# A change to a kernel

A Trainium2 kernel in Tile for eight cores. Each change is traced through the code before it is run; then its result is given, and at the end why.

## The inputs

From the reference program:

~~~python
kernel_name = 'mk_adaln_ffn_d1_seqx_r2_c54201'
_drawn_inputs = setup_float32
def setup_float32(seed: int=0):
    np.random.seed(seed)
    _w = jnp.asarray
    def _rec_inputs():
        import jax
        import jax.numpy as jnp
        _rk = jax.random.key(0)
        x = -0.000125 + 0.9999 * jax.random.normal(jax.random.fold_in(_rk, 1), (8, 512, 1024), jnp.float32)
        _lenS = 512 - jax.random.randint(jax.random.fold_in(_rk, 7), (8,), 0, max(1, 512 // 4) + 1, jnp.int32)
        _lenS2 = 512 - jax.random.randint(jax.random.fold_in(_rk, 8), (8,), 0, max(1, 512 // 4) + 1, jnp.int32)
        cond_2048 = 0.000782532 + 0.100527 * jax.random.normal(jax.random.fold_in(_rk, 11), (8, 1024), jnp.float32)
        return (x, cond_2048)
    x, cond_2048 = _rec_inputs()
    def _L0_cond_setup():
        import jax, jax.numpy as jnp
        import numpy as np
        key = jax.random.key(0)
        k1, k2, k3 = jax.random.split(key, 3)
        B, L, D, K = (4, 2048, 1024, 4)
        x = jax.random.normal(k1, (B, L, D), dtype=jnp.float32)
        w = jax.random.normal(k2, (K, 1, D), dtype=jnp.float32) * 0.1
        b = jax.random.normal(k3, (D,), dtype=jnp.float32) * 0.1
        return {'x': x, 'w': w, 'b': b}
    _L0_cond_all = _L0_cond_setup()
    _L0_cond_in = {k: v for k, v in _L0_cond_all.items() if k in ('b',)}
    del _L0_cond_all
    def _L0_ffn_setup():
        import jax, jax.numpy as jnp
        import numpy as np
        B, S, H, E = (2, 2048, 1024, 8)
        key = jax.random.key(0)
        k1, k2, k3 = jax.random.split(key, 3)
        x = jax.random.normal(k1, (B, S, H), dtype=jnp.float32)
        w_router = jax.random.normal(k2, (E, H), dtype=jnp.float32) * (1.0 / np.sqrt(H))
        w_experts = jax.random.normal(k3, (E, H, H), dtype=jnp.float32) * (1.0 / np.sqrt(H))
        return {'x': x, 'w_router': w_router, 'w_experts': w_experts}
    _L0_ffn_all = _L0_ffn_setup()
    _L0_ffn_in = {k: v for k, v in _L0_ffn_all.items() if k in ('w_router', 'w_experts')}
    del _L0_ffn_all
    return {'x': x, 'cond_2048': cond_2048, 'L0_cond_b': _L0_cond_in['b'], 'L0_ffn_w_router': _L0_ffn_in['w_router'], 'L0_ffn_w_experts': _L0_ffn_in['w_experts']}
def setup_float32(seed=0):
    import zlib
    import numpy as np
    out = dict(_drawn_inputs(seed))
    spreads = {}
    factors = {}
    for name, (base, spread) in spreads.items():
        noise = np.random.default_rng([zlib.crc32(name.encode()), seed]).standard_normal(out[name].shape)
        drawn = base * np.exp(spread * noise) if base else spread * noise
        out[name] = jnp.asarray(drawn.astype(out[name].dtype))
    for name, factor in factors.items():
        out[name] = (out[name] * factor).astype(out[name].dtype)
    return out
def setup_inputs():
    return {k: jnp.asarray(v).astype(jnp.bfloat16) for k, v in setup_float32(0).items()}
~~~

## The kernel

This version passes the check below.

~~~python
from concourse import mybir
import concourse.bass as bass
import numpy as np
import ml_dtypes
from concourse.libnrt import PhysicalAddress, logical_to_physical_core_id
from concourse.kernels.custom_comms.operand import get_peer_info
bf = mybir.dt.bfloat16
f32 = mybir.dt.float32
i32 = mybir.dt.int32
ALU = mybir.AluOpType
AX = mybir.AxisListType
ALL = [list(range(8))]
NQ, S = 2, 3
ROW = 1026
def input_shard_spec():
    return {}
def _pa(logical):
    return PhysicalAddress.from_phys(logical_to_physical_core_id(logical, 0, trn_type="TRN2"))
def _peer(a, b):
    i = get_peer_info(a, b)
    return i.peer_pid, i.peer_routing_id, i.peer_dma_mask
def kernel(tc, ins, outs):
    nc = tc.nc
    x = ins["x"][:].flatten_outer_dims()
    w = ins["cond_2048"][:]
    b = ins["L0_cond_b"][:]
    wr = ins["L0_ffn_w_router"][:]
    W = ins["L0_ffn_w_experts"][:].flatten_outer_dims()
    out = outs[0][:].flatten_outer_dims()
    V, A, T, G = nc.vector, nc.scalar, nc.tensor, nc.gpsimd
    bfc = np.zeros((128, 640), dtype=ml_dtypes.bfloat16)
    bfc[:, 0:128] = np.eye(128)
    bfc[:, 128:256] = 1.0
    bfc[:, 256:384] = np.triu(np.ones((128, 128)), 1) - 1.0
    bfc[:, 384:512] = np.arange(128)[None, :]
    bfc[:, 512:576] = np.tile(np.eye(64), (2, 1))
    for j in range(2):
        o = 576 + 16 * j
        for pr in range(4):
            bfc[2 * pr + 1 - j, o + pr] = 1.0
        for e in range(8):
            bfc[8 + e, o + 4 + e] = 1.0
        if j == 0:
            bfc[16, o + 12] = 1.0
    bfc_d = nc.inline_tensor(bfc)
    fc = np.zeros((128, 336), dtype=np.float32)
    fc[:, 0:8] = 8 - np.arange(8)
    fc[:, 8:16] = 1.0
    fc[:, 16:24] = 0.0
    fc[:, 24:32] = np.arange(8)
    fc[:, 32:40] = 128.0 * S
    fc[:, 32] = 128.0 * (S - 1)
    fc[:, 40:48] = 128.0
    fc[:, 40] = 0.0
    fc[:, 48:48 + S] = 128.0 * np.arange(S)
    fc[:, 48] = -1.0
    fc[:, 52:52 + S] = 128.0 * (np.arange(S) - 1)
    fc[:, 56] = np.arange(128) + 1
    fc[:, 57:65] = np.arange(8)
    fc[:, 65] = 7 * S
    fc[:, 66:73] = np.arange(7) * S + 2
    for r in range(8):
        for q in range(NQ):
            for ch in range(2):
                o = 80 + 32 * ch + 2 * (r * NQ + q)
                fc[:, o] = 128.0 * (r * 4 + ch * NQ + q)
                fc[:, o + 1] = 128.0 * (r * NQ + q)
    fc[:, 144:272] = 1.0
    fc[:, 144:272:16] = 0.0
    fc[:, 272:304] = 1.0
    fc_d = nc.inline_tensor(fc)
    pc = np.zeros((8, 16), dtype=np.float32)
    pc[:, 0:8] = np.eye(8)
    pc[:, 8:8 + S] = (8 - np.arange(8))[:, None] * 8192.0 + 128.0 * np.arange(S)[None, :]
    pc_d = nc.inline_tensor(pc)
    pid = nc.partition_id()
    pidg = G.partition_id()
    ET = mybir.EngineType
    from contextlib import ExitStack
    def some(gen, n):
        for _ in range(n):
            if next(gen, "end") == "end":
                return
            yield
    def run(*gens):
        gens = list(gens)
        while gens:
            for g in list(gens):
                if next(g, "end") == "end":
                    gens.remove(g)
    with ExitStack() as es:
        pool = es.enter_context(tc.sbuf_pool(name="sb", bufs=1))
        rot = es.enter_context(tc.sbuf_pool(name="rot", bufs=2))
        rg = es.enter_context(tc.sbuf_pool(name="rg", bufs=3))
        pp = es.enter_context(tc.psum_pool(name="ps", bufs=2))
        pt = es.enter_context(tc.psum_pool(name="pt", bufs=2))
        pl = es.enter_context(tc.psum_pool(name="pl", bufs=1))
        fes = es.enter_context(ExitStack())
        front = fes.enter_context(tc.sbuf_pool(name="front", bufs=1))
        es.enter_context(tc.manual_schedule(engines={ET.PE, ET.Activation, ET.DVE, ET.Pool, ET.SP}))
        E = [pool.tile([128, 8, NQ], f32, name="E%d" % ch) for ch in range(2)]
        y_all = [nc.dram_tensor("y_all%d" % ch, [8, NQ, 128, 1024], bf) for ch in range(2)]
        recv = [pool.tile([128, 7 * S + 1, 1024], bf, name="recv0"), pool.tile([128, 7 * S + 1, 1024], bf, name="recv1")]
        recvi = pool.tile([128, 2, 7 * S + 1], i32, name="recvi")
        resi = [pool.tile([128, S], i32, name="resi%d" % ch) for ch in range(2)]
        res = [pool.tile([128, S, 1024], bf, name="res%d" % ch) for ch in range(2)]
        ces = es.enter_context(ExitStack())
        cc = ces.enter_context(tc.collective(replica_groups=ALL, shared_outs=[E[0][:], E[1][:], y_all[0][:], y_all[1][:], recv[0][:], recv[1][:], recvi[:]], sems=12))
        WT = pool.tile([128, 2, 8, 1024], bf, name="WT")
        Wn = [pool.tile([128, 8, 1024], bf, name="Wn%d" % i) for i in range(2)]
        wb = Wn[1][0:17, 0, :]
        cb = pool.tile([128, 640], bf, name="cb")
        nc.scalar.dma_start(out=wb[0:8, :], in_=w)
        nc.sync.dma_start(out=cb[:], in_=bfc_d[:])
        G.dma_start(out=wb[16:17, :], in_=b.unsqueeze(0))
        nc.scalar.dma_start(out=wb[8:16, :], in_=wr)
        ident, ones, ltri, iota, id64 = cb[:, 0:128], cb[:, 128:256], cb[:, 256:384], cb[:, 384:512], cb[:, 512:576]
        flat = recv[1][:].rearrange("p s f -> p (s f)")
        xs = [[WT[:, 1, 2 * a + j, :] for j in range(2)] for a in range(4)]
        x2 = flat[:, 0:8288].rearrange("p (h c) -> p h c", c=518)
        G.memset(x2[:, :, 0:6], 0.0)
        warm = front.tile([128, 128], bf, name="warm")
        V.memset(warm[:], 0.0)
        V.memset(xs[0][1][0:1, :], 0.0)
        for a in range(4):
            nc.sync.dma_start(out=xs[a][0][:], in_=x[bass.ds(pid * 512 + a * 128, 128), :])
            if a == 0:
                nc.sync.dma_start(out=xs[a][1][1:128, :], in_=x[bass.ds(pid * 512, 127), :])
            else:
                nc.sync.dma_start(out=xs[a][1][:], in_=x[bass.ds(pid * 512 + a * 128 - 1, 128), :])
        act0 = front.tile([128, 1], bf, name="act0")
        A.copy(act0[:], warm[:, 0:1])
        cf = pool.tile([128, 336], f32, name="cf")
        nc.scalar.dma_start(out=cf[:], in_=fc_d[:])
        desc, caps, wmask, sid, sid0, pcol = cf[:, 0:8], cf[:, 32:40], cf[:, 40:48], cf[:, 48:48 + S], cf[:, 52:52 + S], cf[:, 56:57]
        nidx, lsrc, smask, sones = cf[:, 57:65], cf[:, 65:73], cf[:, 144:272], cf[:, 272:304]
        cp = pool.tile([128, 16], f32, name="cp")
        nc.scalar.dma_start(out=cp[:], in_=pc_d[bass.ds(pid, 1), :].to_broadcast([128, 16]))
        bb = front.tile([128, 1024], bf, name="bb")
        nc.scalar.dma_start(out=bb[:], in_=b.partition_broadcast(128))
        def load_w(eng, k, row, h):
            eng.dma_start(out=Wn[k][:, h, :], in_=W[bass.ds(row * 1024 + h * 128, 128), :])
        for h in range(5):
            load_w(nc.sync, 0, pid, h)
        wm = pt.tile([128, 8, 128], bf, name="tp")
        for i in range(28):
            T.transpose(wm[:, 0, :], warm[:], warm[:])
        pw = pl.tile([128, 16, 16], f32, name="pm")
        for hg in range(16):
            for j in range(2):
                T.matmul(pw[64 * j:64 * j + 64, hg, 0:13], lhsT=wb[:, hg * 64:(hg + 1) * 64], rhs=cb[0:17, 576 + 16 * j:576 + 16 * j + 13],
                         start=True, stop=True)
        w2f = front.tile([128, 16, 13], f32, name="w2f")
        V.tensor_copy(w2f[:], pw[:, :, 0:13])
        w2b = front.tile([128, 16, 13], bf, name="w2b")
        V.tensor_copy(w2b[:], pw[:, :, 0:13])
        D = Wn[1][:, 2:7, :].rearrange("p a f -> p (a f)").rearrange("p (h k c) -> p h k c", k=4, c=80)
        Vf = Wn[1][:, 1, :].bitcast(f32).rearrange("p (h k e) -> p h k e", k=4, e=8)
        G.tensor_tensor(Vf, w2f[:, :, 0:4].unsqueeze(3).to_broadcast([128, 16, 4, 8]),
                        w2f[:, :, 4:12].unsqueeze(2).to_broadcast([128, 16, 4, 8]), op=ALU.mult)
        G.tensor_copy(D[:, :, :, 64:72], Vf)
        G.tensor_tensor(D[:, :, :, 72:80], Vf, D[:, :, :, 64:72], op=ALU.subtract)
        for q in range(4):
            (G if q == 3 else V).tensor_tensor(D[:, 4 * q:4 * q + 4, :, 0:64], id64.unsqueeze(1).unsqueeze(1).to_broadcast([128, 4, 4, 64]),
                                               w2b[:, 4 * q:4 * q + 4, 0:4].unsqueeze(3).to_broadcast([128, 4, 4, 64]), op=ALU.mult)
        def put_x(a):
            for g in range(2):
                px = pt.tile([128, 8, 128], bf, name="tp")
                for h in range(8):
                    for j in range(2):
                        hg = g * 8 + h
                        T.transpose(px[64 * j:64 * j + 64, h, :], xs[a][j][:, hg * 64:(hg + 1) * 64], ident)
                A.copy(x2[:, g * 8:g * 8 + 8, 6 + a * 128:6 + (a + 1) * 128], px[:])
        def put_wt(k, buf, fks):
            for fk in fks:
                px = pt.tile([128, 8, 128], bf, name="tp")
                for hk in range(8):
                    T.transpose(px[:, hk, :], Wn[k][:, fk, hk * 128:(hk + 1) * 128], ident)
                dst = WT[:, bass.ds(buf, 1), :, fk * 128:(fk + 1) * 128].rearrange("p a h f -> p (a h) f") if not isinstance(buf, int) else WT[:, buf, :, fk * 128:(fk + 1) * 128]
                if not isinstance(buf, int) and fk % 2:
                    V.tensor_copy(dst, px[:])
                else:
                    A.copy(dst, px[:])
        cst = pool.tile([128, 8], f32, name="cst")
        def const_logits():
            pc_ = pl.tile([128, 8], f32, name="pm")
            for hg in range(16):
                T.matmul(pc_[:], lhsT=w2b[:, hg, 12:13].to_broadcast([128, 128]), rhs=w2b[:, hg, 4:12], start=(hg == 0), stop=(hg == 15))
            V.tensor_copy(cst[:], pc_[:])
        ls_, ets, parts = {}, {}, [pool.tile([128, NQ, 3, 16], f32, name="parts%d" % ch) for ch in range(2)]
        def top(ch):
            ls = pool.tile([128, NQ, 8], f32, name="ls%d" % ch)
            ls_[ch] = ls
            if ch == 0:
                V.tensor_reduce(ls[:], lgs[:].rearrange("p q (l e) -> p q e l", l=2), axis=AX.X, op=ALU.add)
            else:
                V.tensor_reduce(ls[:], parts[1][:].rearrange("p q k (l e) -> p q e (k l)", l=2), axis=AX.X, op=ALU.add)
            yield
            V.tensor_tensor(ls[:], ls[:], cst[:].unsqueeze(1).to_broadcast([128, NQ, 8]), op=ALU.add)
            yield
            mx = pool.tile([128, NQ], f32, name="mx%d" % ch)
            V.tensor_reduce(mx[:], ls[:], axis=AX.X, op=ALU.max)
            yield
            eq = pool.tile([128, NQ, 8], f32, name="eq%d" % ch)
            V.tensor_tensor(eq[:], ls[:], mx[:].unsqueeze(2).to_broadcast([128, NQ, 8]), op=ALU.is_equal)
            yield
            V.tensor_tensor(eq[:], eq[:], desc.unsqueeze(1).to_broadcast([128, NQ, 8]), op=ALU.mult)
            yield
            et = pool.tile([128, NQ], f32, name="et%d" % ch)
            V.tensor_reduce(et[:], eq[:], axis=AX.X, op=ALU.max)
            ets[ch] = et
            yield
        def send_e(ch):
            cc.remote_dma_broadcast_einops(E[ch][:], ets[ch][:], remote_sem=cc.sems[ch], repeat="R p f -> S p R f")
            cc.wait_inc(cc.sems[ch], 16, acquire=[E[ch][:]])
        def conv(a):
            py = pp.tile([128, 2, 512], f32, name="mm")
            pe = pl.tile([128, 4, 80], f32, name="lg")
            for hg in range(16):
                o = pe[:, hg - 12, :] if hg >= 12 else py[:, hg // 6, (hg % 6) * 80:(hg % 6) * 80 + 80]
                for pr in range(4):
                    T.matmul(o, lhsT=x2[:, hg, a * 128 + 2 * pr:a * 128 + 2 * pr + 128], rhs=D[:, hg, pr, :], start=(pr == 0), stop=(pr == 3))
            return py[:, :, 0:480].rearrange("p b (g c) -> p b g c", c=80), pe
        def logits(ch):
            lg = pl.tile([128, NQ, 16], f32, name="lg")
            for q in range(NQ):
                for hg in range(16):
                    for pr in range(4):
                        o = (ch * NQ + q) * 128 + 2 * pr
                        T.matmul(lg[:, q], lhsT=x2[:, hg, o:o + 128], rhs=D[:, hg, pr, 64:80], start=(hg == 0 and pr == 0), stop=(hg == 15 and pr == 3))
            return lg
        def partial(a, pv):
            py, pe = pv
            t = parts[1]
            V.tensor_reduce(t[:, a % NQ, 0:2, :], py[:, :, :, 64:80].rearrange("p b g k -> p b k g"), axis=AX.X, op=ALU.add)
            V.tensor_reduce(t[:, a % NQ, 2, :], pe[:, :, 64:80].rearrange("p g k -> p k g"), axis=AX.X, op=ALU.add)
        def conv_e(a, pv):
            py, pe = pv
            y = xs[a][1] if a < 2 else res[1][:, a - 2, :]
            V.tensor_tensor(y[:, 768:1024].rearrange("p (g c) -> p g c", c=64), pe[:, :, 0:64], bb[:, 768:1024].rearrange("p (g c) -> p g c", c=64), op=ALU.add)
            V.tensor_tensor(y[:, 0:768].rearrange("p (b g c) -> p b g c", b=2, c=64), py[:, :, :, 0:64],
                            bb[:, 0:768].rearrange("p (b g c) -> p b g c", b=2, c=64), op=ALU.add)
            return y
        def send_y(a, y):
            cc.remote_dma_broadcast_einops(y_all[a // NQ][:, a % NQ], y[:], remote_sem=cc.sems[2 + a], repeat="R p f -> S R p f")
        def wait_y(a):
            cc.wait_inc(cc.sems[2 + a], 16, acquire=[y_all[a // NQ][:, a % NQ]])
        J = 8 * NQ
        held = pool.tile([128, 1], f32, name="held")
        V.memset(held[:], -1.0)
        class Meta:
            def __init__(self, ch):
                self.ch, self.c = ch, 0
                self.regs, self.b, self.n = {}, {}, {}
                self.OHR = pool.tile([128, J, 128], bf, name="OHR")
            def sm(self, n, dt=f32):
                self.c += 1
                return pool.tile([128] + (n if isinstance(n, list) else [n]), dt, name="m%d_%d" % (self.ch, self.c))
            def onehot(self):
                sm = self.sm
                self.Ej = E[self.ch][:].rearrange("p r a -> p (r a)")
                self.OH = OH = sm([8, J], bf)
                V.tensor_tensor(OH[:], self.Ej.unsqueeze(1).to_broadcast([128, 8, J]), desc.unsqueeze(2).to_broadcast([128, 8, J]), op=ALU.is_equal)
            def counts(self):
                sm = self.sm
                OHf = self.OH[:].rearrange("p e j -> p (e j)")
                self.pm = pm = pl.tile([128, 2, 8 * J], f32, name="pm")
                T.matmul(pm[:, 0], lhsT=ones, rhs=OHf, start=True, stop=True)
                T.matmul(pm[:, 1], lhsT=ltri, rhs=OHf, start=True, stop=True)
                self.inc = sm([8, J])
            def scan(self):
                pm = self.pm
                V.tensor_tensor_scan(self.inc[:].rearrange("p e j -> p (e j)"), smask, pm[:, 0], 0.0, op0=ALU.mult, op1=ALU.add)
            def ranks(self):
                sm, OH = self.sm, self.OH
                rk = sm([8, J])
                rkf = rk[:].rearrange("p e j -> p (e j)")
                V.tensor_tensor(rkf, self.inc[:].rearrange("p e j -> p (e j)"), self.pm[:, 1], op=ALU.add)
                yield
                V.tensor_tensor(rkf, rkf, OH[:].rearrange("p e j -> p (e j)"), op=ALU.mult)
                yield
                rkt = sm(J, i32)
                V.tensor_reduce(rkt[:], rk[:].rearrange("p e j -> p j e"), axis=AX.X, op=ALU.max)
                yield
                ri, ki = sm(J, i32), sm(J, i32)
                V.tensor_scalar(out=ri[:], in0=rkt[:], scalar1=127, scalar2=None, op0=ALU.bitwise_and)
                V.tensor_scalar(out=ki[:], in0=rkt[:], scalar1=-128, scalar2=None, op0=ALU.bitwise_and)
                yield
                rb = sm(J, bf)
                V.tensor_copy(rb[:], ri[:])
                Kt = sm(J)
                V.scalar_tensor_tensor(Kt[:], in0=self.Ej, scalar=8192.0, in1=ki[:], op0=ALU.mult, op1=ALU.add)
                self.Kt = Kt
                yield
                OHR = self.OHR
                h = J // 2
                V.tensor_tensor(OHR[:, 0:h], rb[:, 0:h].unsqueeze(2).to_broadcast([128, h, 128]), iota.unsqueeze(1).to_broadcast([128, h, 128]), op=ALU.is_equal)
                self.match(0, 1, cp[:, 8:9])
                yield
                V.tensor_tensor(OHR[:, h:J], rb[:, h:J].unsqueeze(2).to_broadcast([128, h, 128]), iota.unsqueeze(1).to_broadcast([128, h, 128]), op=ALU.is_equal)
                yield
                self.invert(0, 1)
                yield
            def match(self, s0, s1, key):
                n = s1 - s0
                sm = self.sm
                Mt = sm([J, n])
                V.tensor_tensor(Mt[:], self.Kt[:].unsqueeze(2).to_broadcast([128, J, n]), key.unsqueeze(1).to_broadcast([128, J, n]), op=ALU.is_equal)
                R = sm([J, 2, n], bf)
                P = sm([J, n], bf)
                V.tensor_scalar(out=P[:], in0=Mt[:], scalar1=pcol, scalar2=None, op0=ALU.mult)
                o = 80 + 32 * self.ch
                V.tensor_tensor(R[:], Mt[:].unsqueeze(2).to_broadcast([128, J, 2, n]), cf[:, o:o + 2 * J].rearrange("p (j k) -> p j k", k=2).unsqueeze(3).to_broadcast([128, J, 2, n]), op=ALU.mult)
                self.RP = (R, P)
            def invert(self, s0, s1):
                n = s1 - s0
                R, P = self.RP
                inv = pl.tile([128, 2, n], f32, name="pm")
                invf = inv[:].rearrange("p k s -> p (k s)")
                for j in range(J):
                    T.matmul(invf, lhsT=self.OHR[:, j, :], rhs=R[:, j].rearrange("p k s -> p (k s)"), start=(j == 0), stop=False)
                    T.matmul(inv[:], lhsT=self.OHR[:, j, :], rhs=P[:, j].unsqueeze(1).to_broadcast([128, 2, n]), start=False, stop=(j == J - 1))
                gi = self.sm([2, n], i32)
                V.tensor_scalar(out=gi[:], in0=inv[:], scalar1=-1.0, scalar2=0.0, op0=ALU.add, op1=ALU.max)
                si = self.sm(n, i32)
                em = self.sm(n)
                V.tensor_scalar(out=em[:], in0=inv[:, 0], scalar1=0.0, scalar2=8192.0, op0=ALU.is_equal, op1=ALU.mult)
                V.scalar_tensor_tensor(si[:], in0=inv[:, 0], scalar=-1.0, in1=em[:], op0=ALU.add, op1=ALU.add)
                for s in range(s0, s1):
                    V.tensor_copy(resi[self.ch][:, s:s + 1], si[:, s - s0:s - s0 + 1])
                    self.gi[s] = gi[:, :, s - s0:s - s0 + 1]
            gi, si = None, None
            def slots(self):
                sm = self.sm
                self.gi = {}
                m = sm(8, i32)
                V.tensor_scalar(out=m[:], in0=self.inc[:, :, J - 1], scalar1=127.0, scalar2=None, op0=ALU.add)
                yield
                Tn = sm(8, i32)
                V.tensor_scalar(out=Tn[:], in0=m[:], scalar1=-128, scalar2=None, op0=ALU.bitwise_and)
                yield
                fx = sm([S + 1, 8])
                own = fx[:, S, :]
                V.tensor_tensor(own, Tn[:], caps, op=ALU.min)
                yield
                ov = sm(8)
                V.tensor_tensor(ov[:], Tn[:], own, op=ALU.subtract)
                fs = sm([S, 8])
                V.tensor_tensor(fs[:], sid.unsqueeze(2).to_broadcast([128, S, 8]), own.unsqueeze(1).to_broadcast([128, S, 8]), op=ALU.is_ge)
                yield
                oo = sm([2, 8])
                V.tensor_tensor_scan(oo[:, 1], sones[:, 0:8], ov[:], 0.0, op0=ALU.mult, op1=ALU.add)
                fw = sm([S, 8])
                V.tensor_tensor(fw[:], fs[:], wmask.unsqueeze(1).to_broadcast([128, S, 8]), op=ALU.mult)
                yield
                V.tensor_tensor(oo[:, 0], oo[:, 1], ov[:], op=ALU.subtract)
                fi = sm([S, 8])
                V.tensor_tensor_scan(fi[:].rearrange("p s d -> p (s d)"), sones[:, 0:8 * S], fw[:].rearrange("p s d -> p (s d)"), 0.0, op0=ALU.mult, op1=ALU.add)
                yield
                v3 = sm([3, 8])
                V.tensor_copy(v3[:], cf[:, 8:32].rearrange("p (k e) -> p k e", k=3))
                V.tensor_tensor(fx[:, 0:S, :], fi[:], fw[:], op=ALU.subtract)
                V.scalar_tensor_tensor(v3[:, 1], in0=desc, scalar=8192.0, in1=oo[:, 0], op0=ALU.mult, op1=ALU.subtract)
                yield
                V.tensor_scalar(out=fx[:, S - 1, :], in0=fx[:, S - 1, :], scalar1=fi[:, S - 2, 7:8], scalar2=None, op0=ALU.subtract)
                V.tensor_scalar(out=fx[:, S - 2, :], in0=fi[:, S - 2, :], scalar1=-1.0, scalar2=fi[:, S - 1, 7:8], op0=ALU.mult, op1=ALU.add)
                yield
                V.tensor_scalar(out=fx[:, 0:S, 0], in0=sid0, scalar1=fi[:, S - 1, 7:8], scalar2=None, op0=ALU.add)
                V.tensor_tensor(v3[:, 1], v3[:, 1], caps, op=ALU.add)
                yield
                self.fs, self.fx, self.ovt = fs, fx, oo[:, 1, 7:8]
                fm = sm([S + 1, 8])
                V.tensor_tensor(fm[:], fx[:], cp[:, 0:8].unsqueeze(1).to_broadcast([128, S + 1, 8]), op=ALU.mult)
                yield
                g = sm(S + 1)
                V.tensor_reduce(g[:], fm[:], axis=AX.X, op=ALU.add)
                yield
                fr = sm(S)
                V.tensor_scalar(out=fr[:], in0=sid, scalar1=g[:, S:S + 1], scalar2=None, op0=ALU.is_ge)
                M2 = sm([S, 2, 8])
                V.tensor_tensor(M2[:], g[:, 0:S].unsqueeze(2).unsqueeze(3).to_broadcast([128, S, 2, 8]), oo[:].unsqueeze(1).to_broadcast([128, S, 2, 8]), op=ALU.is_ge)
                yield
                M = sm([S, 8])
                V.tensor_tensor(M[:], M2[:, :, 0], M2[:, :, 1], op=ALU.subtract)
                ok = sm(S)
                V.tensor_tensor(ok[:], fr[:], cp[:, 8:8 + S], op=ALU.mult)
                yield
                V.tensor_tensor(M[:], M[:], fr[:].unsqueeze(2).to_broadcast([128, S, 8]), op=ALU.mult)
                V.tensor_tensor(ok[:], cp[:, 8:8 + S], ok[:], op=ALU.subtract)
                yield
                Q = sm([3, S, 8])
                V.tensor_tensor(Q[:], M[:].unsqueeze(1).to_broadcast([128, 3, S, 8]), v3[:].unsqueeze(2).to_broadcast([128, 3, S, 8]), op=ALU.mult)
                yield
                tri = sm([3, S])
                V.tensor_reduce(tri[:], Q[:], axis=AX.X, op=ALU.add)
                yield
                key = sm(S)
                V.tensor_tensor(key[:], g[:, 0:S], tri[:, 0], op=ALU.mult)
                V.tensor_tensor(ok[:], ok[:], tri[:, 1], op=ALU.add)
                yield
                V.tensor_tensor(key[:], key[:], ok[:], op=ALU.add)
                self.key, self.tri = key, tri
                yield
            def rows(self):
                self.match(1, S, self.key[:, 1:S])
                yield
                self.invert(1, S)
                yield
            def weights(self, s):
                sm, tri = self.sm, self.tri
                regs = self.regs[s] = sm(3, i32)
                v, xe = tri[:, 0, s:s + 1], tri[:, 2, s:s + 1]
                ne = sm(1)
                V.tensor_tensor(ne[:], held[:], xe, op=ALU.not_equal)
                d = sm(1)
                V.tensor_tensor(d[:], xe, held[:], op=ALU.subtract)
                V.tensor_copy(regs[:, 0:1], v)
                V.tensor_copy(regs[:, 2:3], xe)
                yield
                V.tensor_tensor(regs[:, 1:2], ne[:], v, op=ALU.mult)
                V.scalar_tensor_tensor(held[:], in0=d[:], scalar=v, in1=held[:], op0=ALU.mult, op1=ALU.add)
                yield
            def listing(self):
                sm = self.sm
                f = sm(8)
                p8 = sm(8)
                V.tensor_copy(f[:], self.fs[:, S - 1, :])
                V.tensor_copy(p8[:], self.fx[:, S - 1, :])
                yield
                V.tensor_copy(f[:, 0:1], self.fs[:, S - 2, 0:1])
                V.tensor_copy(p8[:, 0:1], self.fx[:, S - 2, 0:1])
                yield
                v = sm(8)
                V.tensor_scalar(out=v[:], in0=p8[:], scalar1=self.ovt, scalar2=None, op0=ALU.is_ge)
                yield
                V.tensor_tensor(v[:], v[:], f[:], op=ALU.mult)
                yield
                V.tensor_scalar(out=v[:], in0=v[:], scalar1=-1.0, scalar2=1.0, op0=ALU.mult, op1=ALU.add)
                yield
                c = sm(8)
                V.tensor_tensor_scan(c[:], sones[:, 0:8], v[:], 0.0, op0=ALU.mult, op1=ALU.add)
                vs = sm(8)
                V.tensor_tensor(vs[:], v[:], lsrc, op=ALU.mult)
                yield
                q = sm([8, 8])
                V.tensor_tensor(p8[:], c[:], v[:], op=ALU.subtract)
                yield
                V.tensor_tensor(q[:], nidx.unsqueeze(2).to_broadcast([128, 8, 8]), p8[:].unsqueeze(1).to_broadcast([128, 8, 8]), op=ALU.is_equal)
                yield
                V.tensor_tensor(q[:], q[:], vs[:].unsqueeze(1).to_broadcast([128, 8, 8]), op=ALU.mult)
                yield
                l8 = sm(8)
                V.tensor_reduce(l8[:], q[:], axis=AX.X, op=ALU.add)
                yield
                li = sm(9, i32)
                V.tensor_copy(li[:, 0:8], l8[:])
                V.tensor_tensor(li[:, 8:9], c[:, 7:8], cp[:, 0:1], op=ALU.mult)
                self.li = li
                yield
            def load_regs(self, s):
                r, en = self.regs[s], [ET.PE, ET.Activation, ET.DVE]
                self.b[s] = nc.values_load(r[0:1, 0:1], engines=en, min_val=0, max_val=1)
                self.n[s] = nc.values_load(r[0:1, 1:2], engines=en, min_val=0, max_val=1)
        def gather_x(m, ss):
            for s in ss:
                t = rg.tile([128, 1024], bf, name="xg")
                G.indirect_dma_start(out=t[:], out_offset=None, in_=x, in_offset=bass.IndirectOffsetOnAxis(ap=m.gi[s][:, 0], axis=0))
                m.xg.append(t)
        def gather_y(m, ss):
            for s in ss:
                t = rg.tile([128, 1024], bf, name="yg")
                G.indirect_dma_start(out=t[:], out_offset=None, in_=y_all[m.ch][:].rearrange("r q p f -> (r q p) f"),
                                     in_offset=bass.IndirectOffsetOnAxis(ap=m.gi[s][:, 1], axis=0))
                m.yg.append(t)
        def fetch(m, s):
            e = nc.values_load(m.regs[s][0:1, 2:3], engines=[ET.SP], min_val=0, max_val=7)
            n = nc.values_load(m.regs[s][0:1, 1:2], engines=[ET.SP], min_val=0, max_val=1)
            with tc.If(n == 1):
                for h in range(8):
                    load_w(nc.sync, s % 2, e, h)
        def foreign(m, s):
            m.load_regs(s)
            with tc.If(m.n[s] == 1):
                put_wt(s % 2, m.b[s], range(8))
        def slot_t(m, s):
            px = pt.tile([128, 8, 128], bf, name="tp")
            for hk in range(8):
                T.transpose(px[:, hk, :], m.yg[s][:, hk * 128:(hk + 1) * 128], ident)
            m.yT[s] = rot.tile([128, 8, 128], bf, name="yT")
            A.copy(m.yT[s][:], px[:])
        def slot_m(m, s):
            pm = m.pm_[s] = pp.tile([128, 1024], f32, name="mm")
            fs = [slice(f * 512, (f + 1) * 512) for f in range(2)]
            for f in range(2):
                T.matmul(pm[:, fs[f]], lhsT=ident, rhs=m.xg[s][:, fs[f]], start=True, stop=False)
            rs = res[m.ch][:, s, :]
            for f in range(2):
                for hk in range(8):
                    wt = WT[:, bass.ds(m.b[s], 1), hk, fs[f]].rearrange("p a d -> p (a d)") if s else WT[:, 0, hk, fs[f]]
                    T.matmul(pm[:, fs[f]], lhsT=m.yT[s][:, hk, :], rhs=wt, start=False, stop=(hk == 7))
                A.copy(rs[:, fs[f]], pm[:, fs[f]])
        def send(cc, items, first, also=None):
            for arm in tc.SwitchCoreId([ET.Pool], n=128):
                r = arm.logical % 8
                base = arm.logical - r
                dst = _pa(base)
                if r == 0:
                    if first:
                        cc.wait_entry_barrier(synchronizes=[])
                    tot = sum(bin(_peer(_pa(base + q), dst)[2]).count("1") for q in range(1, 8))
                    if also:
                        also()
                    for ch, s, sem in items:
                        acq = [recv[ch][:, s:7 * S:S, :]]
                        if s == 0:
                            acq.append(recvi[:, ch, 0:7 * S])
                        cc.wait_inc(sem, tot * (len(acq) + (1 if first else 0)), acquire=acq)
                    continue
                pnc, rid, mask = _peer(arm.pa, dst)
                for ch, s, sem in items:
                    if s == 0:
                        cc.remote_dma(recvi[:, ch, (r - 1) * S:r * S], resi[ch][:], remote_sem=sem, pid=pnc, routing_id=rid, dma_engine_mask=mask)
                    n = 2 if first else 1
                    for c in range(n):
                        cs = slice(c * 1024 // n, (c + 1) * 1024 // n)
                        cc.remote_dma(recv[ch][:, (r - 1) * S + s, cs], res[ch][:, s, cs], remote_sem=sem, pid=pnc, routing_id=rid, dma_engine_mask=mask)
                if also:
                    also()
        def put(src, idx):
            ii = G.indirect_dma_start(out=out, out_offset=bass.IndirectOffsetOnAxis(ap=idx, axis=0), in_=src, in_offset=None,
                                      bounds_check=4095, oob_is_err=False)
            tc.add_to_no_dep_group("sc", ii.ins)
            tc.declare_no_dep(ii.ins, group="sc", reason="disjoint rows")
        def scatter(ch, s, rs):
            for r in rs:
                k = (r - 1) * S + s
                if r < 8:
                    put(recv[ch][:, k, :], recvi[:, ch, k:k + 1])
                else:
                    put(res[ch][:, s, :], resi[ch][:, s:s + 1])
        mark = nc.dram_tensor("mark", [1, 8], f32)
        def after(t):
            nc.sync.dma_start(out=mark[:], in_=t)
        def keep(m):
            V.tensor_copy(recv[m.ch][:, 7 * S, :], res[m.ch][:, 1, :])
            V.tensor_copy(recvi[:, m.ch, 7 * S:7 * S + 1], resi[m.ch][:, 1:2])
        def scatter_list(m):
            lidx = pool.tile([128, 8], i32, name="lidx%d" % m.ch)
            cnt = nc.values_load(m.li[0:1, 8:9], engines=[ET.Pool, ET.DVE], min_val=0, max_val=8)
            def go(n):
                if n == 8:
                    return
                with tc.If(cnt > n):
                    k = nc.values_load(m.li[0:1, n:n + 1], engines=[ET.DVE], min_val=0, max_val=7 * S)
                    st = rg.tile([128, 1024], bf, name="st")
                    V.tensor_copy(st[:], recv[m.ch][:, bass.ds(k, 1), :].rearrange("p a f -> p (a f)"))
                    V.tensor_copy(lidx[:, n:n + 1], recvi[:, m.ch, bass.ds(k, 1)])
                    put(st[:], lidx[:, n:n + 1])
                    go(n + 1)
            go(0)
        with ces:
            put_x(0)
            const_logits()
            put_x(1)
            lgs = logits(0)
            run(top(0))
            send_e(0)
            after(ls_[0][0:1, 0, :])
            for h in range(5, 8):
                load_w(nc.sync, 0, pid, h)
            p0 = conv(0)
            y0 = conv_e(0, p0)
            send_y(0, y0)
            p1 = conv(1)
            mA, mB = Meta(0), Meta(1)
            for m in (mA, mB):
                m.xg, m.yg, m.yT, m.pm_ = [], [], {}, {}
            mA.onehot()
            mA.counts()
            y1 = conv_e(1, p1)
            send_y(1, y1)
            mA.scan()
            put_x(2)
            put_x(3)
            p2 = conv(2)
            put_wt(0, 0, [0, 1])
            sA, sB = mA.slots(), mB.slots()
            rA = mA.ranks()
            run(some(rA, 8), some(sA, 10))
            run(rA)
            put_wt(0, 0, [2, 3])
            partial(2, p2)
            y2 = conv_e(2, p2)
            p3 = conv(3)
            put_wt(0, 0, [4, 5, 6, 7])
            partial(3, p3)
            gather_x(mA, [0])
            wait_y(0)
            wait_y(1)
            gather_y(mA, [0])
            run(top(1), some(sA, 6))
            send_e(1)
            y3 = conv_e(3, p3)
            run(sA)
            send_y(2, y2)
            slot_t(mA, 0)
            run(mA.rows())
            gather_x(mA, [1])
            gather_y(mA, [1])
            gather_x(mA, [2])
            gather_y(mA, [2])
            slot_m(mA, 0)
            mB.onehot()
            mB.counts()
            mB.scan()
            rB = mB.ranks()
            run(some(rB, 6), some(sB, 6), mA.weights(1))
            slot_t(mA, 1)
            run(rB)
            after(res[0][0:1, 0, 0:16].bitcast(f32))
            fetch(mA, 1)
            with tc.If(pidg == 0):
                scatter(0, 0, [8])
            send(cc, [(0, 0, cc.sems[6])], True, lambda: send_y(3, y3))
            with tc.If(pidg == 0):
                scatter(0, 0, range(1, 8))
            foreign(mA, 1)
            slot_m(mA, 1)
            wait_y(2)
            wait_y(3)
            gather_x(mB, [0])
            gather_y(mB, [0])
            run(sB)
            run(mB.weights(1))
            run(mA.weights(2))
            run(mB.weights(2))
            after(mB.yg[0][0:1, 0:16].bitcast(f32))
            fetch(mB, 1)
            fetch(mA, 2)
            send(cc, [(0, 1, cc.sems[7])], False)
            with tc.If(pidg == 0):
                scatter(0, 1, range(1, 8))
            slot_t(mB, 0)
            run(mB.rows())
            slot_m(mB, 0)
            gather_x(mB, [1])
            gather_y(mB, [1])
            send(cc, [(1, 0, cc.sems[9])], False)
            with tc.If(pidg == 0):
                scatter(1, 0, range(1, 8))
            slot_t(mB, 1)
            foreign(mB, 1)
            slot_m(mB, 1)
            keep(mA)
            keep(mB)
            run(mA.listing(), mB.listing())
            slot_t(mA, 2)
            foreign(mA, 2)
            fetch(mB, 2)
            gather_x(mB, [2])
            gather_y(mB, [2])
            slot_m(mA, 2)
            send(cc, [(1, 1, cc.sems[10])], False)
            with tc.If(pidg == 0):
                scatter(1, 1, range(1, 8))
                scatter(1, 0, [8])
            slot_t(mB, 2)
            foreign(mB, 2)
            slot_m(mB, 2)
            send(cc, [(0, 2, cc.sems[8]), (1, 2, cc.sems[11])], False)
        scatter_list(mA)
        scatter_list(mB)
~~~

## The check

Each version is built for the chip and then run in the instruction-level simulator with its race detector on. The run must end, and the outputs must be finite and agree with the reference within bounds. A version can fail by a data race, a semaphore race, a deadlock, NaN or inf, wrong values, a read of memory that it has not written, or a refusal by the build. The simulator fills memory that was never written with NaN and refuses most reads of bytes that still belong to an earlier tile. Tile gives a tile its slot at its first write; tiles of one tag take their slots in the order in which the code first writes them, while other ready work may be reordered; a deadlock over slots is found when the kernel is built.

## Change 1, to the kernel above

~~~diff
--- before.py
+++ after.py
@@ -171,9 +171,13 @@
                         hg = g * 8 + h
                         T.transpose(px[64 * j:64 * j + 64, h, :], xs[a][j][:, hg * 64:(hg + 1) * 64], ident)
                 A.copy(x2[:, g * 8:g * 8 + 8, 6 + a * 128:6 + (a + 1) * 128], px[:])
-        def put_wt(k, buf, fks):
+        def keep_warm(px, n):
+            for i in range(n):
+                T.transpose(px[:, 0, :], ident, ident)
+        def put_wt(k, buf, fks, n=0):
             for fk in fks:
                 px = pt.tile([128, 8, 128], bf, name="tp")
+                keep_warm(px, n)
                 for hk in range(8):
                     T.transpose(px[:, hk, :], Wn[k][:, fk, hk * 128:(hk + 1) * 128], ident)
                 dst = WT[:, bass.ds(buf, 1), :, fk * 128:(fk + 1) * 128].rearrange("p a h f -> p (a h) f") if not isinstance(buf, int) else WT[:, buf, :, fk * 128:(fk + 1) * 128]
@@ -234,14 +238,18 @@
             t = parts[1]
             V.tensor_reduce(t[:, a % NQ, 0:2, :], py[:, :, :, 64:80].rearrange("p b g k -> p b k g"), axis=AX.X, op=ALU.add)
             V.tensor_reduce(t[:, a % NQ, 2, :], pe[:, :, 64:80].rearrange("p g k -> p k g"), axis=AX.X, op=ALU.add)
+        def ytile(a):
+            return xs[a][1] if a < 2 else res[1][:, a - 2, :]
+        def conv_e1(a, pv):
+            V.tensor_tensor(ytile(a)[:, 768:1024].rearrange("p (g c) -> p g c", c=64), pv[1][:, :, 0:64], bb[:, 768:1024].rearrange("p (g c) -> p g c", c=64), op=ALU.add)
+        def conv_e2(a, pv):
+            V.tensor_tensor(ytile(a)[:, 0:768].rearrange("p (b g c) -> p b g c", b=2, c=64), pv[0][:, :, :, 0:64],
+                            bb[:, 0:768].rearrange("p (b g c) -> p b g c", b=2, c=64), op=ALU.add)
         def conv_e(a, pv):
-            py, pe = pv
-            y = xs[a][1] if a < 2 else res[1][:, a - 2, :]
-            V.tensor_tensor(y[:, 768:1024].rearrange("p (g c) -> p g c", c=64), pe[:, :, 0:64], bb[:, 768:1024].rearrange("p (g c) -> p g c", c=64), op=ALU.add)
-            V.tensor_tensor(y[:, 0:768].rearrange("p (b g c) -> p b g c", b=2, c=64), py[:, :, :, 0:64],
-                            bb[:, 0:768].rearrange("p (b g c) -> p b g c", b=2, c=64), op=ALU.add)
-            return y
-        def send_y(a, y):
+            conv_e1(a, pv)
+            conv_e2(a, pv)
+        def send_y(a):
+            y = ytile(a)
             cc.remote_dma_broadcast_einops(y_all[a // NQ][:, a % NQ], y[:], remote_sem=cc.sems[2 + a], repeat="R p f -> S R p f")
         def wait_y(a):
             cc.wait_inc(cc.sems[2 + a], 16, acquire=[y_all[a // NQ][:, a % NQ]])
@@ -461,14 +469,17 @@
                 r, en = self.regs[s], [ET.PE, ET.Activation, ET.DVE]
                 self.b[s] = nc.values_load(r[0:1, 0:1], engines=en, min_val=0, max_val=1)
                 self.n[s] = nc.values_load(r[0:1, 1:2], engines=en, min_val=0, max_val=1)
+        XG = [pool.tile([128, 1024], bf, name="xg%d" % i) for i in range(3)]
+        YG = [pool.tile([128, 1024], bf, name="yg%d" % i) for i in range(3)]
+        hold = [[0, 1, 2], [0, 1, 0]]
         def gather_x(m, ss):
             for s in ss:
-                t = rg.tile([128, 1024], bf, name="xg")
+                t = XG[hold[m.ch][s]]
                 G.indirect_dma_start(out=t[:], out_offset=None, in_=x, in_offset=bass.IndirectOffsetOnAxis(ap=m.gi[s][:, 0], axis=0))
                 m.xg.append(t)
         def gather_y(m, ss):
             for s in ss:
-                t = rg.tile([128, 1024], bf, name="yg")
+                t = YG[hold[m.ch][s]]
                 G.indirect_dma_start(out=t[:], out_offset=None, in_=y_all[m.ch][:].rearrange("r q p f -> (r q p) f"),
                                      in_offset=bass.IndirectOffsetOnAxis(ap=m.gi[s][:, 1], axis=0))
                 m.yg.append(t)
@@ -482,8 +493,9 @@
             m.load_regs(s)
             with tc.If(m.n[s] == 1):
                 put_wt(s % 2, m.b[s], range(8))
-        def slot_t(m, s):
+        def slot_t(m, s, n=0):
             px = pt.tile([128, 8, 128], bf, name="tp")
+            keep_warm(px, n)
             for hk in range(8):
                 T.transpose(px[:, hk, :], m.yg[s][:, hk * 128:(hk + 1) * 128], ident)
             m.yT[s] = rot.tile([128, 8, 128], bf, name="yT")
@@ -569,16 +581,16 @@
             for h in range(5, 8):
                 load_w(nc.sync, 0, pid, h)
             p0 = conv(0)
-            y0 = conv_e(0, p0)
-            send_y(0, y0)
+            conv_e(0, p0)
+            send_y(0)
             p1 = conv(1)
             mA, mB = Meta(0), Meta(1)
             for m in (mA, mB):
                 m.xg, m.yg, m.yT, m.pm_ = [], [], {}, {}
             mA.onehot()
             mA.counts()
-            y1 = conv_e(1, p1)
-            send_y(1, y1)
+            conv_e(1, p1)
+            send_y(1)
             mA.scan()
             put_x(2)
             put_x(3)
@@ -590,42 +602,43 @@
             run(rA)
             put_wt(0, 0, [2, 3])
             partial(2, p2)
-            y2 = conv_e(2, p2)
+            conv_e1(2, p2)
             p3 = conv(3)
-            put_wt(0, 0, [4, 5, 6, 7])
+            run(sA)
+            run(mA.rows(), mA.weights(1))
+            put_wt(0, 0, [4, 5, 6, 7], 5)
             partial(3, p3)
+            run(top(1))
+            conv_e2(2, p2)
+            conv_e(3, p3)
             gather_x(mA, [0])
             wait_y(0)
             wait_y(1)
             gather_y(mA, [0])
-            run(top(1), some(sA, 6))
+            gather_x(mA, [1])
             send_e(1)
-            y3 = conv_e(3, p3)
-            run(sA)
-            send_y(2, y2)
-            slot_t(mA, 0)
-            run(mA.rows())
-            gather_x(mA, [1])
             gather_y(mA, [1])
+            send_y(2)
             gather_x(mA, [2])
             gather_y(mA, [2])
+            slot_t(mA, 0, 14)
             slot_m(mA, 0)
             mB.onehot()
             mB.counts()
             mB.scan()
             rB = mB.ranks()
-            run(some(rB, 6), some(sB, 6), mA.weights(1))
+            run(some(rB, 6), some(sB, 6))
             slot_t(mA, 1)
-            run(rB)
             after(res[0][0:1, 0, 0:16].bitcast(f32))
             fetch(mA, 1)
             with tc.If(pidg == 0):
                 scatter(0, 0, [8])
-            send(cc, [(0, 0, cc.sems[6])], True, lambda: send_y(3, y3))
+            send(cc, [(0, 0, cc.sems[6])], True, lambda: send_y(3))
             with tc.If(pidg == 0):
                 scatter(0, 0, range(1, 8))
             foreign(mA, 1)
             slot_m(mA, 1)
+            run(rB)
             wait_y(2)
             wait_y(3)
             gather_x(mB, [0])
@@ -646,19 +659,20 @@
             gather_x(mB, [1])
             gather_y(mB, [1])
             send(cc, [(1, 0, cc.sems[9])], False)
-            with tc.If(pidg == 0):
+            with tc.If(pidg == 0) as cmp:
                 scatter(1, 0, range(1, 8))
+            with cmp.Else():
+                gather_x(mB, [2])
+                gather_y(mB, [2])
             slot_t(mB, 1)
             foreign(mB, 1)
             slot_m(mB, 1)
+            slot_t(mA, 2)
+            foreign(mA, 2)
+            fetch(mB, 2)
             keep(mA)
             keep(mB)
             run(mA.listing(), mB.listing())
-            slot_t(mA, 2)
-            foreign(mA, 2)
-            fetch(mB, 2)
-            gather_x(mB, [2])
-            gather_y(mB, [2])
             slot_m(mA, 2)
             send(cc, [(1, 1, cc.sems[10])], False)
             with tc.If(pidg == 0):
~~~

### Trace

1. Hunks in order.
 - `keep_warm(px, n)` adds n PE transposes into `px[:, 0, :]` (PSUM tag `tp`); `put_wt` gets n.
 - `conv_e` splits into `conv_e1` (reads `pe`, tag `lg`, 1 buffer) and `conv_e2` (reads `py`, tag `mm`, 2 buffers). `ytile` names the destination and `send_y(a)` looks it up.
 - `XG`/`YG`: six fixed `pool` tiles replace the `rg` tags `xg`/`yg`; `hold = [[0,1,2],[0,1,0]]`.
 - `slot_t` gets n.
 - Schedule: `run(sA)`, `mA.rows()` and `mA.weights(1)` move before `put_wt(0,0,[4..7],5)`. `top(1)` and `conv_e2(2)`/`conv_e(3)` come before the gathers, `gather_x(mA,[1])` before `send_e(1)`, `send_y(2)` after `gather_y(mA,[1])`.
 - `run(rB)` moves after `slot_m(mA,1)`.
 - B2 gathers move into an `Else` of `If(pidg == 0)`; `keep` and `listing` move after `fetch(mB,2)`.

2. `keep_warm`: `px` is [128, 8, 128] bf16, 2048 bytes, one bank. In, identity and output are bf16, `ident` being a slice of `cb`. The later hk=0 transpose overwrites `px[:, 0, :]`. These bf16 transposes never accumulate, and PE matmuls start and complete in program order (the Trainium skill, TensorE page), so the bytes copied out are the real ones. The copy reads after hk=7.

3. PSUM `lg`, one buffer: could `pe` of conv(3) land on `pe` of conv(2) unread? The readers of pe2 are `partial(2, p2)` and `conv_e1(2, p2)`, both written before `conv(3)`. For pe3 the readers are `partial(3)` and `conv_e(3)`, and no `lg` tile follows. No circular slot wait.

4. PSUM `mm`, two buffers: py0 to 0, py1 to 1, py2 to 0 (after `conv_e(0)`), py3 to 1 (after `conv_e(1)`). `conv_e2(2)` is late, but the next `mm` tile is in `slot_m(mA,0)`, after `conv_e2(2)` and `conv_e(3)`. On DVE nothing ahead of those reads needs slot_m.

5. PSUM `pm`, one buffer. New order: pw, pc_, mA.pm, inv A(0,1), inv A(1,3), mB.pm, inv B(0,1), inv B(1,3). mA.pm is last read in the first step of `ranks`; mB.pm likewise in `some(rB, 6)`, before rB's `invert`. Nothing in between takes `pm`.

6. `OHR` is one `pool` tag with bufs=1, and both Metas hold a tile of it. mB's first write is step 6 of rB. mA's last read is the `invert(1, S)` of `mA.rows()`, now still earlier. Does rB stopping after 6 steps lose something? Steps: add, mult, rkt, ri/ki, rb/Kt, OHR first half plus match. The remaining two write the second half and invert. No other user of `OHR` sits between, and `run(rB)` precedes `gather_x(mB,[0])`, which needs `mB.gi[0]`. `gi` was made by the first step of sB.

7. mA metadata: after `some(sA,10)`, `run(sA)` finishes `self.key, self.tri`. `run(mA.rows(), mA.weights(1))` comes after it, and both names exist. `match(1,S,...)` uses `Kt` from rA, finished. `gi[1]`, `gi[2]` and `resi[0]` slots 1, 2 are written before the gathers and before the first send. `held` is updated in the order A1, B1, A2, B2 as earlier. The `sm` counter still gives unique names.

8. `top(1)` needs `parts[1]` for q=0 and 1: `partial(2)` and `partial(3)` both precede it, and `cst` is long ready. `ets[1]` exists before `send_e(1)`.

9. y data: `ytile(0)`, `ytile(1)` are `xs[a][1]`, written after put_x(a) read them; `ytile(2)`, `ytile(3)` are `res[1][:, 0]`, `res[1][:, 1]`. `conv_e2(2)` completes y2 before `send_y(2)`; `conv_e(3)` completes y3 before `send_y(3)` in `also`. `slot_m(mB,0)` overwrites `res[1][:, 0]` only after `wait_y(2)`/`wait_y(3)` in the code.

10. Pool queue and cores: gather A0x, wait y0, wait y1, gather A0y, A1x, send_e(1) with its wait of 16 on sems[1], A1y, send_y(2). Every core has sent `E[0]`, y0 and y1 earlier and reaches send_e(1) needing nothing that its peers send later. Core 0 calls `also()` before `cc.wait_inc(sem, ...)`, so y3 leaves before it blocks on sems[6]; the other cores' (0,0) sends need no y3. No cycle. Each semaphore keeps one use and its count.

11. Alias of `x2` on `recv[1]`: remote writes into core 0's recv[1] start with the (1,0) send, after `wait_y(3)`. Core 0's y3 follows its conv(3), the last x2 read. That chain is intact.

12. XG/YG reuse: B0 writes XG[0] and YG[0] after `slot_m(mA,0)`/`slot_t(mA,0)`; B1 writes index 1 after `slot_m(mA,1)`; B2 writes index 0 after `slot_t(mB,0)` and `slot_m(mB,0)`. A2 keeps index 2 to itself until `slot_m(mA,2)`. Tile tracks these write-after-read edges.

13. Does core 0 lack B2 data? It takes the If arm, so XG[0]/YG[0] keep B0's rows: written and finite, in tiles never released. Core 0 computes `res[1][:, 2]` from them. Who reads that? In `send`, r == 0 only waits. The local scatters are `scatter(0,0,[8])` and `scatter(1,0,[8])`, `keep` copies slot 1, and `lsrc` is r*3+2 for r = 1..7 (the slot-2 rows of senders) and `fc[:, 65] = 21` (kept slot 1). `caps[0] = 256` and `wmask[0] = 0` give core 0 two slots. Slot 2 of core 0 is discarded.

14. On cores 1 to 7 the Else gathers run on Pool with `mB.gi[2]`, set by `run(mB.rows())` before. `with cmp.Else()` directly follows its If; both arms use Pool and `pidg`, a Pool value. PE's later reads of YG[0]/XG[0] depend on DMAs inside one arm; Tile generates those semaphores. On core 0 the previous writer, gather B0, was already awaited by PE in `slot_t(mB,0)`. The lists are appended once at trace time, so `mB.xg[2]` exists.

15. Weights: `foreign(mA,2)` reads Wn[0] before `fetch(mB,2)` overwrites it, and `slot_m(mB,1)` precedes foreign A2's WT writes. `keep` still follows `slot_m(mB,1)` and writes recv index 21, outside acquired indices 0 to 20. The yT order A0, A1, B0, B1, A2, B2 matches its consumption with two buffers.

16. Space: six 2048-byte tiles join `pool` (+12288) and two three-buffer tags leave `rg` (-12288). `rg` keeps `st`. Growth is zero.

17. No fault found. The riskiest new access is core 0's read of `mB.xg[2]`/`mB.yg[2]` without a gather, closed by `caps[0] = 128*(S-1)` and by `lsrc`, which never names core 0's slot 2. The semaphore balance of the If/Else arms is the remaining risk. The forecast is that the version passes.

Verdict before the run: it passes the check (chance of passing: 84 in 100).

### Result

The version passed the check.

## Why change 1 passed

A near version read memory that it had not written, or went out of bounds:

~~~text
concourse.bass_interp.WorkerFailure: Worker process crashed during simulation: 1 (exit code 1)
Worker 1 raised RuntimeError: Attempt to read data for sbuf tensor xg_2597 (id: 140) accessed memory that's potentially conflicting with
- xg_1972 (line 474, id: 110)
~~~

From that version to this one:

~~~diff
--- before.py
+++ after.py
@@ -470,12 +470,15 @@
                 self.b[s] = nc.values_load(r[0:1, 0:1], engines=en, min_val=0, max_val=1)
                 self.n[s] = nc.values_load(r[0:1, 1:2], engines=en, min_val=0, max_val=1)
+        XG = [pool.tile([128, 1024], bf, name="xg%d" % i) for i in range(3)]
+        YG = [pool.tile([128, 1024], bf, name="yg%d" % i) for i in range(3)]
+        hold = [[0, 1, 2], [0, 1, 0]]
         def gather_x(m, ss):
             for s in ss:
-                t = rg.tile([128, 1024], bf, name="xg")
+                t = XG[hold[m.ch][s]]
                 G.indirect_dma_start(out=t[:], out_offset=None, in_=x, in_offset=bass.IndirectOffsetOnAxis(ap=m.gi[s][:, 0], axis=0))
                 m.xg.append(t)
         def gather_y(m, ss):
             for s in ss:
-                t = rg.tile([128, 1024], bf, name="yg")
+                t = YG[hold[m.ch][s]]
                 G.indirect_dma_start(out=t[:], out_offset=None, in_=y_all[m.ch][:].rearrange("r q p f -> (r q p) f"),
                                      in_offset=bass.IndirectOffsetOnAxis(ap=m.gi[s][:, 1], axis=0))
~~~

The fragile place is the `Else` arm that now holds `gather_x(mB, [2])` and `gather_y(mB, [2])`. The core with `pidg == 0` skips both, yet its PE still runs `slot_t(mB, 2)` and `slot_m(mB, 2)` on those tiles.

In the near version `t = rg.tile([128, 1024], bf, name="xg")` makes a fresh tile for B2, the sixth on a three-buffer tag. Its only write stands in the skipped arm, so the slot still belongs to an earlier tile when PE reads it. The message fits that: reading one `xg` tile, `xg_2597`, meets an earlier one, `xg_1972`. It does not say which gather filled the earlier tile. A2's tile is still to be read by `slot_m(mA, 2)` at that point, while B0's last reader, `slot_m(mB, 0)`, already stands before the arm, so B0's slot is the one already free in code order. The message says Worker 1; which core that worker is, the text does not show.

`hold = [[0, 1, 2], [0, 1, 0]]` puts B2 in `XG[0]` and `YG[0]`, the same tile objects that B0's unconditional gathers filled. The skipping core therefore reads written, finite B0 rows.

Its stale product goes nowhere. `fc[:, 32] = 128.0 * (S - 1)` gives expert core 0 two slots, `send` ships its `items` only from `r != 0`, and `lsrc` entry 0 is 21, the row that `keep` fills from slot 1. On the other cores B2 overwrites index 0 after `slot_t(mB, 0)` and `slot_m(mB, 0)`, while A2 keeps index 2. The ownership rule comes from the check's text and the message.

On a chip. No chip run of this version is shown, and a pass in the simulator leaves that open.

The trace in hindsight. The forecast was right. Step 13 decided it, with step 12 for the reuse.

Step 13: "`lsrc` is r*3+2 for r = 1..7" is false; `np.arange(7) * S + 2` gives 2, 5, ..., 20, that is (r-1)*3+2. Also in step 13, "r == 0 only waits" is false: that arm also calls `also()`, which sends y3.

Step 10: "before it blocks on sems[6]" is false of `cc.wait_inc` itself, which executes nothing by default; later accesses of the acquired buffers wait. For the same reason the waits on y0, y1 and `sems[1]`, which that step lists in the Pool queue, are not entries of it: `gather_y` waits because it reads `y_all`.

Step 14 has "gather B0, was already awaited by PE in slot_t(mB,0)": true of `YG[0]` only; `XG[0]` is first read in `slot_m(mB, 0)`. It also rested on Tile generating the right waits across the arms, which the pass settles for the simulator.

To carry over. When a gather moves into one arm of an `If` while its reader stays outside, check on the skipping core that the tile read there was already written as that same tile, and that the stale result is discarded.
